# A change to a kernel

A Trainium2 kernel in raw Bass. Each change is traced through the code before it is run; then its result is given, and at the end why.

## The inputs

From the reference program:

~~~python
kernel_name = 'mk_conv_preact_d2_conv_nchw256_r4_8675ad'
~~~

The reference program's inputs, by name, type and shape:

~~~text
x: float32 [32, 64, 56, 56]
L0_conv_weight: float32 [64, 64, 3, 3]
L0_conv_scale: float32 [64]
L1_conv_v_reduce: float32 [16, 64]
L1_conv_g_reduce: float32 [16]
L1_conv_b_reduce: float32 [16]
L1_conv_bn_gamma: float32 [16]
L1_conv_bn_beta: float32 [16]
L1_conv_bn_mean: float32 [16]
L1_conv_bn_var: float32 [16]
L1_conv_v_span: float32 [784, 16]
L1_conv_g_span: float32 [784]
L1_conv_b_span: float32 [784]
~~~

## The kernel

This version passes the check below. Parts that the changes do not touch are left out, as marked.

~~~python
from contextlib import ExitStack
import concourse.bass as bass
from concourse import mybir
F32 = mybir.dt.float32
F16 = mybir.dt.float16
BF16 = mybir.dt.bfloat16
U32 = mybir.dt.uint32
ALU = mybir.AluOpType
ACT = mybir.ActivationFunctionType
AX = mybir.AxisListType
B, C, H, W = 32, 64, 56, 56
PAIRS = B // 2
HW = H * W
GROUPS, GC = 16, 4
O = 16
HALVES, OH = 2, 8
K, PAD = 7, 3
TAPS = K * K
PY, PX = 4, 2
POS = PY * PX
IY, IX = PY + K - 1, PX + K - 1
PLANES = (((0, 0, 0, 7), (0, 1, 1, 7), (0, 2, 2, 7), (0, 3, 3, 7), (0, 4, 4, 7),
           (1, 0, 5, 7), (1, 1, 6, 7), (1, 2, 112, 1)),
          tuple((0, a, a, 7) for a in range(5)) + ((1, 3, 5, 7), (1, 4, 6, 7)))
COPIED_PLANES = 5
JY, JX = H // PY, 4
J = JY * JX
E = W // (PX * JX)
N = J * 8
GP = GROUPS // 2
ORDER = (0, 2, 4, 6, 1, 3, 5, 7)
UNITS = E * GP
CY, XW = 32, 64
COLS = 2 * XW
PART = 2 * CY * C
CR = 8
CHUNKS = H // CR
CW = CR * W
XS, WS = 256.0, 1024.0
EPS = 1e-5
TINY = 1e-30
C_ID, C_SEL = 0, 128
C_G = C_SEL + POS * 384
C_E = C_G + 128
C_R = C_E + 48
C_M = C_R + 256
C_N = C_M + 2
P_SCALE, P_G, P_B, P_GAMMA, P_BETA, P_MEAN, P_VAR, P_VT = range(8)
P_ROW = P_VT + O
P_CONV = P_ROW + C
P_N = P_CONV + 9 * C
FIRST_LOADS, LOADS, ZEROS = 16 * 3, 16 * 6, 4
XLOAD, STORE = 16 * 8, 16 * 8
FIRSTLOAD, SECONDLOAD = 16 * 8, 16 * 2
COPY = JY * 128
DWRITE = 16 * 2
SPREAD = 16 * 16
STAT0_AT, MEAN_AT = 7, 5
CONV_AT = {11: 0, 12: 1, 14: 2, 17: 3}
OUT1_AT = {19: 0, 20: 1}
STAT1_AT, STAT2_AT = 21, 23
GROUP_AT, VARIANCE_AT, AFFINE_AT = 19, 21, 22
T_AT = {28: 0, 30: 1, 34: 2, 36: 3}
RED_AT = {37: 0, 38: 1}
OUT0_AT = {46: 0, 49: 1}
ARRANGE1_AT, ARRANGE0_AT = 13, 43
SUMS_B, BIAS, SUMS_A, ROWS_AT = 3, 6, 7, 7
COPY_AT = {0: 0, 1: 1, 2: 2, 3: 3}
def turns(pairs):
    order = [("conv", 0, k) for k in range(4)] + [("sel", 0, k) for k in range(4)]
    order += [("t", 0, k) for k in range(4)] + [("red", 0, k) for k in range(2)]
    for p in range(pairs):
        for n in range(UNITS):
            order.append(("unit", p, n))
            if p + 1 < pairs and n in CONV_AT:
                order.append(("conv", p + 1, CONV_AT[n]))
            if p > 0 and n in OUT1_AT:
                order.append(("out", p - 1, 2 + OUT1_AT[n]))
            if p + 1 < pairs and n in T_AT:
                order.append(("t", p + 1, T_AT[n]))
            if p + 1 < pairs and n in RED_AT:
                order.append(("red", p + 1, RED_AT[n]))
            if n in OUT0_AT:
                order.append(("out", p, OUT0_AT[n]))
    return order + [("out", pairs - 1, 2), ("out", pairs - 1, 3)]
def build(nc, x, consts, params, span, gb_all, out, pairs=PAIRS):
    xv = x.rearrange("(p b) (g c) h w -> p b c g (h w)", b=2, c=GC)
    ov = out.rearrange("(p b) (g c) h w -> p b c g (h w)", b=2, c=GC)
    TURNS = turns(pairs)
    TURN = {t: i for i, t in enumerate(TURNS)}
    EALL = pairs * E
    with ExitStack() as ctx:
        def sb(name, shape, dt=F32):
            return ctx.enter_context(nc.sbuf_tensor(name, shape, dt))
        def sem(name):
            return ctx.enter_context(nc.semaphore(name))
# ... lines 97 to 99 left out
        wbias = sb("wbias", [128, 2, GROUPS, 32], F16)
# ... lines 101 to 104 left out
        R = sb("relu", [128, 2, HALVES, 2 * HW // POS])
        prod = sb("prod", [128, 2, HALVES, N])
        folded = sb("folded", [128, 8, N])
        osb = sb("osb", [128, N])
        U = sb("rows", [128, GROUPS, JY, 8])
        V = sb("blocks", [128, JY, GROUPS, 8])
        rsum = V[:].rearrange("p y g n -> p (y g n)")[:, 0:PX * 2 * HW // POS].rearrange("p (x n) -> p x n", x=PX)
        ident = sb("ident", [128, 128])
        gmat = sb("gmat", [128, 128])
        esum = sb("esum", [128, 48])
        back = sb("back", [128, 2, 128])
        convw = sb("convw", [128, 9, 128], BF16)
        wred = sb("wred", [128, 2, 32])
        mask = sb("mask", [128, 2])
        scale = sb("scale", [128, 1])
        red_scale = sb("red_scale", [128, 1])
        red_bias = sb("red_bias", [128, 1])
        alpha = sb("alpha", [128, 1])
        sm = sb("small", [128, 64])
        rowsums = sb("rowsums", [128, H])
        bn = sb("bn", [128, CHUNKS, 6])
        mv = sb("mv", [128, 2])
        Ybank = [ctx.enter_context(nc.psum_tensor(f"ybank{i}", [128, 2, 512], F32)) for i in range(3)]
        Obank = ctx.enter_context(nc.psum_tensor("obank", [128, 512], F32))
        Mbank = ctx.enter_context(nc.psum_tensor("mbank", [128, 512], F32))
        D = nc.dram_tensor("parts_dram", (2, 2, 128, PART), F16, kind="Internal").ap()
        G = nc.dram_tensor("sums_dram", (2, 128, N), F32, kind="Internal").ap()
        first_loaded = sem("first_loaded")
# ... lines 133 to 143 left out
        x_loaded = sem("x_loaded")
        stored = sem("stored")
        part_ready = sem("part_ready")
        sum_ready = sem("sum_ready")
        stat_ready = sem("stat_ready")
        stat_read = sem("stat_read")
        nmean_ready = sem("nmean_ready")
        sgn_ready = sem("sgn_ready")
        conv_ready = sem("conv_ready")
        conv_added = sem("conv_added")
        stats_ready = sem("stats_ready")
        var_ready = sem("var_ready")
        std_ready = sem("std_ready")
        affine_ready = sem("affine_ready")
# ... lines 158 to 169 left out
        prod_done = sem("prod_done")
        fold_done = sem("fold_done")
        osum_done = sem("osum_done")
        o_read = sem("o_read")
# ... lines 174 to 178 left out
        def bank(kind, p, k):
            return Ybank[TURN[kind, p, k] % 3]
        def read_by(kind, p, k):
            return {"unit": (prod_done, UNITS * p + k + 1), "conv": (conv_added, 4 * p + k + 1),
                    "sel": (sel_read, k + 1), "t": (low_done, 4 * p + k + 1), "red": (r_done, 2 * p + k + 1),
                    "out": (out_added, 4 * p + k + 1)}[kind]
        def image(p):
            return xs[:, p % 3, :].rearrange("p (h w) -> p h w", w=W)
        xn4 = xn[:].rearrange("p (cy x y) -> p cy x y", x=XW, y=2)
        Ev = parts[:].rearrange("m l s (y n) -> m l s y n", y=2)
        def by_chunk(k):
            return range(2 * k, min(2 * k + 2, CHUNKS))
        tmp = X1[:].rearrange("p a n -> p (a n)").bitcast(F32)
        tmp16 = X1[:].rearrange("p a n -> p (a n)")
        t_sel = tmp[0:TAPS, 0:POS * 384]
# ... lines 194 to 206 left out
        t_b16 = tmp16[0:TAPS, 20032:20064].rearrange("t (l n) -> t l n", l=2)
        def col(i):
            return sm[:, i:i + 1]
        (S_SUM, S_NMEAN, S_GM, S_D, S_T, S_VE, S_SD, S_Y, S_U, S_RS, S_NB) = range(11)
        def cols(i, n):
            return sm[:, i:i + n]
        s_squares, s_roots, s_inverse, s_scratch = cols(20, 2), cols(22, 2), cols(24, 2), cols(26, 2)
        block = ctx.enter_context(nc.Block())
        @block.sync
        def _(sp):
            def load(p):
                for b in range(2):
                    for c in range(GC):
                        sp.dma_start(xs[4 * b + c:128:8, p % 3, :], xv[p][b][c]).then_inc(x_loaded, 16)
            def store(p):
                sp.wait_ge(out_added, 4 * (p + 1))
                for b in range(2):
                    for c in range(GC):
                        sp.dma_start(ov[p][b][c], xs[4 * b + c:128:8, p % 3, :]).then_inc(stored, 16)
            def parts_out(p, k):
                sp.wait_ge(low_done, 4 * p + k + 1)
                if p > 0:
                    sp.wait_ge(d_written[k], DWRITE * p)
                for l in range(2):
                    sp.dma_start(D[p % 2, l].rearrange("m (y h n) -> m y h n", y=2, h=4)[:, :, k, :],
                                 Ev[:, l, k % 2]).then_inc(d_written[k], 16)
            def plane(e, l, a):
                p = e // E
                first = ((p % 2) * 2 + l) * 128 * PART + 4 * JX * (e % E) * PART
                return bass.AP(tensor=D.tensor, offset=first + (a % 2) * (CY // 2) * 128 + (a // 2) * 128,
                               ap=[[PART, 16], [4 * PART, JX], [1, JY * 128]])
            def first_stack(e):
                if e >= 3:
                    sp.wait_ge(y_ready, GP * (e - 2))
                    sp.wait_ge(first_in[e % 3], FIRSTLOAD * (e // 3))
                for k in range(4):
                    sp.wait_ge(d_written[k], DWRITE * (e // E + 1))
                for l, a, row, step in PLANES[0]:
                    sp.dma_start(X1[row:row + 15 * step + 1:step, e % 3, :],
                                 plane(e, l, a)).then_inc(first_in[e % 3], 16)
            def second_stack(e):
                sp.wait_ge(copied, JX * (e + 1))
                if e >= 2:
                    sp.wait_ge(second_in[e % 2], SECONDLOAD * (e // 2))
                for l, a, row, step in PLANES[1][COPIED_PLANES:]:
                    sp.dma_start(X2[row:row + 15 * step + 1:step, e % 2, :],
                                 plane(e, l, a)).then_inc(second_in[e % 2], 16)
            def spread(p):
                sp.wait_ge(r_done, 2 * (p + 1))
                if p >= 2:
                    sp.wait_ge(prod_done, UNITS * (p - 1))
                for t in range(2):
                    for dy in range(PY):
                        for h in range(HALVES):
                            sp.dma_start(R[64 * t + 16 * dy:64 * t + 16 * dy + 16, p % 2, h, :],
                                         rsum[32 * dy + OH * h:32 * dy + OH * h + OH].rearrange("o x n -> o (x n)")
                                         ).then_inc(r_spread, 16)
            sp.dma_start(gmat[:], consts[:, C_G:C_E]).then_inc(first_loaded, 16)
            sp.dma_start(t_par, params).then_inc(first_loaded, 16)
            sp.dma_start(mask[:], consts[:, C_M:C_N]).then_inc(first_loaded, 16)
            load(0)
            for dst, src in ((t_span, span), (t_gb, gb_all.broadcast_to((128, 2 * TAPS * GROUPS))),
                             (t_sel, consts[0:TAPS, C_SEL:C_G]), (ident[:], consts[:, C_ID:C_ID + 128]),
                             (esum[:], consts[:, C_E:C_R]),
                             (back[:].rearrange("p a b -> p (a b)"), consts[:, C_R:C_M])):
                sp.dma_start(dst, src).then_inc(setup_loaded, 16)
            sp.wait_ge(x_loaded, XLOAD)
            if pairs > 1:
                load(1)
            for k in range(4):
                parts_out(0, k)
            sp.wait_ge(bsel_read, 2)
            sp.wait_ge(sel_read, 4)
            sp.wait_ge(convw_ready, 2)
            sp.wait_ge(zeroed, ZEROS)
            first_stack(0)
            spread(0)
# ... lines 284 to 310 left out
        def _(pool):
            pool.memset(sgn[:].rearrange("p h w -> p (h w)").bitcast(U32), 0).then_inc(zeroed, 1)
            pool.memset(xn[:].bitcast(U32), 0).then_inc(zeroed, 1)
            pool.memset(wbias[:].rearrange("p a b c -> p (a b c)").bitcast(U32), 0).then_inc(zeroed, 1)
            pool.memset(wred[:].rearrange("p a b -> p (a b)").bitcast(U32), 0).then_inc(zeroed, 1)
            for u in range(UNITS * pairs):
                pool.wait_ge(prod_done, u + 1)
                if u >= 8:
                    pool.wait_ge(osum_done, (u - 8) // 4 + 1)
                pool.tensor_tensor(folded[:, u % 8, :], prod[:, u % 2, 0, :], prod[:, u % 2, 1, :],
                                   ALU.add).then_inc(fold_done, 1)
        @block.scalar
        def _(act):
# ... lines 324 to 328 left out
            def setup_roots():
                act.wait_ge(setup_sqrt_in, 1)
                act.activation(t_rt, t_ss, ACT.Sqrt).then_inc(setup_sqrt_out, 1)
                act.activation(s_roots, s_squares, ACT.Sqrt).then_inc(setup_sqrt_out, 1)
            def sign(p):
                act.wait_ge(nmean_ready, p + 1)
                if p > 0:
                    act.wait_ge(conv_ready, 4 * p)
                act.activation(sgn[:, 1:H + 1, 1:W + 1], image(p), ACT.Sign,
                               bias=col(S_NMEAN)).then_inc(sgn_ready, 1)
            def root(p):
                act.wait_ge(var_ready, p + 1)
                act.activation(col(S_SD), col(S_VE), ACT.Sqrt).then_inc(std_ready, 1)
            def normalize(p):
                act.wait_ge(affine_ready, p + 1)
                rows2 = image(p).rearrange("p (k y) w -> p k y w", y=2)
                for y in range(2):
                    act.activation(xn4[:, 1 + y:1 + y + H // 2, PAD:PAD + W, 1 - y], rows2[:, :, y, :], ACT.Identity,
                                   bias=col(S_NB), scale=col(S_RS)).then_inc(xn_ready, 1)
            def high(p, k):
                act.wait_ge(t_ready, 4 * p + k + 1)
                if 4 * p + k >= 2:
                    before = 4 * p + k - 2
                    act.wait_ge(d_written[before % 4], DWRITE * (before // 4 + 1))
                act.activation(Ev[:, 0, k % 2], bank("t", p, k)[:], ACT.Copy).then_inc(high_done, 1)
            def relu(p, k):
                act.wait_ge(r_ready, 2 * p + k + 1)
                if p > 0:
                    act.wait_ge(r_spread, SPREAD * p)
                if p >= 2:
                    act.wait_ge(out_ready, 4 * (p - 1))
                act.activation(rsum[:, k, :].rearrange("m (n b) -> m b n", b=2),
                               bank("red", p, k)[:, :, 0:HW // POS],
                               ACT.Relu, bias=red_bias[:], scale=red_scale[:]).then_inc(r_done, 1)
            def gather(e):
                act.wait_ge(osum_done, 2 * (e + 1))
                if e > 0:
                    act.wait_ge(sums_written, 16 * e)
                act.activation(osb[:], Obank[:, 0:N], ACT.Copy, scale=alpha[:]).then_inc(o_read, 1)
                act.wait_ge(o_read, e + 1)
                if e >= 2:
                    act.wait_ge(rows_in, 16 * (e - 1))
                act.dma_start(G[e % 2], osb[:]).then_inc(sums_written, 16)
            def copy_high(e, j):
                act.wait_ge(first_in[e % 3], FIRSTLOAD * (e // 3 + 1))
                if e >= 2:
                    act.wait_ge(y_ready, GP * (e - 1))
                at = slice(COPY * j, COPY * (j + 1))
                act.activation(X2[:, e % 2, at], X1[:, e % 3, at], ACT.Copy).then_inc(copied, 1)
            def rows(e):
                p, eo = e // E, e % E % 4
                group = 2 * p + (e % E) // 4
                act.wait_ge(sums_written, 16 * (e + 1))
                if group > 0:
                    act.wait_ge(arranged, group)
                if e > 0:
                    act.wait_ge(rows_in, 16 * e)
                src = bass.AP(tensor=G.tensor, offset=(e % 2) * 128 * N, ap=[[JY * 8, 32], [8 * N, 16], [1, JY * 8]])
                act.dma_start(U[32 * eo:32 * eo + 32].rearrange("m g y n -> m g (y n)"), src).then_inc(rows_in, 16)
            def arrange(group):
                p, rows = group // 2, (128, 96)[group % 2]
                act.wait_ge(rows_in, 16 * (E * p + (4, 7)[group % 2]))
                if group > 0:
                    act.wait_ge(out_ready, 2 * group)
                act.wait_ge(r_spread, SPREAD * min(p + 1 + (group % 2 == 0), pairs))
                act.activation(V[0:rows].rearrange("m y g n -> m g y n"), U[0:rows], ACT.Copy).then_inc(arranged, 1)
# ... lines 395 to 406 left out
            for p in range(pairs):
                more = p + 1 < pairs
                for n in range(UNITS):
# ... lines 410 to 417 left out
                        copy_high(e + 1, COPY_AT[n % GP])
                    if n % GP == ROWS_AT and e > 0:
                        rows(e - 1)
                    if more and n == STAT0_AT:
                        sign(p + 1)
                    if more and n == STAT2_AT:
                        root(p + 1)
                        normalize(p + 1)
                    if p > 0 and n == ARRANGE1_AT:
                        arrange(2 * p - 1)
                    if n == ARRANGE0_AT:
# ... lines 429 to 433 left out
        def _(pe):
            def turn(kind, p, k):
                i = TURN[kind, p, k]
                if i >= 3:
                    pe.wait_ge(*read_by(*TURNS[i - 3]))
            def stat(p, n):
                if n == 0:
                    pe.wait_ge(sum_ready, p + 1)
                    rhs = col(S_SUM)
                else:
                    pe.wait_ge(stats_ready, 2 * p + n)
                    rhs = mv[:, 0:1] if n == 1 else col(S_T)
                if 3 * p + n > 0:
                    pe.wait_ge(stat_read, 3 * p + n)
                pe.matmul(Mbank[:, 0:1], gmat[:], rhs, start=True, stop=True).then_inc(stat_ready, 1)
            def conv(p, k):
                turn("conv", p, k)
                if k == 0:
                    pe.wait_ge(sgn_ready, p + 1)
                for i, row in enumerate(by_chunk(k)):
                    for tap in range(9):
                        dh, dw = tap // 3, tap % 3
                        mm = pe.matmul(bank("conv", p, k)[:, i, 0:CW], convw[:, tap, :],
                                       sgn[:, CR * row + dh:CR * row + dh + CR, dw:dw + W],
                                       start=(tap == 0), stop=(tap == 8))
                mm.then_inc(conv_ready, 1)
            def select(k):
                turn("sel", 0, k)
                for i in range(2):
                    at, sel = bank("sel", 0, k), t_sel16[:, 2 * k + i]
                    pe.matmul(at[:, i, 0:256], sel[:, 0, :], t_w16[:, 0, :], start=True, stop=True)
                    pe.matmul(at[:, i, 256:512], sel[:, 1, :], t_w16[:, 0, :], start=True, stop=False)
                    mm = pe.matmul(at[:, i, 256:512], sel[:, 2, :], t_w16[:, 1, :], start=False, stop=True)
                mm.then_inc(sel_ready, 1)
            def select_bias():
                for pos in range(POS):
                    sel, n = t_sel16[:, pos], 32 * pos
                    pe.matmul(Obank[:, n:n + 16], sel[:, 0, :], t_b16[:, 0, :], start=True, stop=True)
                    pe.matmul(Obank[:, n + 16:n + 32], sel[:, 1, :], t_b16[:, 0, :], start=True, stop=False)
                    mm = pe.matmul(Obank[:, n + 16:n + 32], sel[:, 2, :], t_b16[:, 1, :], start=False, stop=True)
                mm.then_inc(bsel_ready, 1)
            def transposes(p, k):
                turn("t", p, k)
                if k == 0:
                    pe.wait_ge(xn_ready, 2 * (p + 1))
                for y in range(2):
                    for h in range(4):
                        cy = 2 * (4 * k + h) + y
                        mm = pe.transpose(bank("t", p, k)[:, y, 128 * h:128 * h + 128],
                                          xn[:, COLS * cy:COLS * cy + COLS], ident[:])
                mm.then_inc(t_ready, 1)
            def reduce(p, k):
                turn("red", p, k)
                for b in range(2):
                    for dy in range(PY):
                        cy, yp = (dy + PAD) // 2, (dy + PAD) % 2
                        rhs = xn4[:, cy:cy + 2 * JY - 1:2, k + PAD:k + PAD + W - 1:2, yp].rearrange("p y x -> p x y")
                        mm = pe.matmul(bank("red", p, k)[32 * dy:32 * dy + 32, b, 0:HW // POS], wred[:, b, :], rhs,
                                       start=True, stop=True)
                mm.then_inc(r_ready, 1)
            def of_group(e, stack, g):
                at = (X1[:, e % 3, :], X2[:, e % 2, :])[stack]
                return at.rearrange("k (j g n) -> k g j n", g=GROUPS, n=8)[:, g]
            def taps(p, n):
# ... lines 498 to 503 left out
                for h in range(HALVES):
                    for stack in range(2):
                        for t in range(2):
                            g = 2 * gp + t
                            mm = pe.matmul(bank("unit", p, n)[64 * t:64 * t + 64, h, 0:N],
                                           wspan[:, stack, g, h, :], of_group(e, stack, g),
                                           start=(stack == 0), stop=(stack == 1))
                mm.then_inc(y_ready, 1)
            def bias(e, stack):
                if stack == 0 and e > 0:
                    pe.wait_ge(o_read, e)
                for i in range(4):
                    for t in range(4):
                        g = 4 * t + i
                        pe.matmul(Obank[32 * t:32 * t + 32, 0:N], wbias[:, stack, g, :],
                                  of_group(e, stack, g), start=(stack == 0 and i == 0), stop=False)
            def sums(e, half):
                pe.wait_ge(fold_done, GP * e + 4 * (half + 1))
                for i in range(4):
                    gp = ORDER[4 * half + i]
                    mm = pe.matmul(Obank[32 * (gp // 2):32 * (gp // 2) + 32, 0:N],
                                   esum[:, 16 - 16 * (gp % 2):48 - 16 * (gp % 2)], folded[:, 4 * half + i, :],
                                   start=False, stop=(half == 1))
                mm.then_inc(osum_done, 1)
            def outputs(p, k):
                turn("out", p, k)
                group, part = k // 2, k % 2
                rows, blocks = (128, 96)[group], (4, 3)[part]
                if part == 0:
                    pe.wait_ge(arranged, 2 * p + group + 1)
                for i in range(2):
                    for n in range(blocks):
                        by = 8 * part + blocks * i + n
                        mm = pe.transpose(bank("out", p, k)[:, i, rows * n:rows * (n + 1)],
                                          V[0:rows, by].rearrange("m g n -> m (g n)"), back[0:rows, group, 0:rows])
                mm.then_inc(out_ready, 1)
            pe.wait_ge(first_loaded, FIRST_LOADS)
            stat(0, 0)
            pe.wait_ge(convw_ready, 2)
            for k in range(4):
                conv(0, k)
            stat(0, 1)
            stat(0, 2)
            pe.wait_ge(taps_ready, 1)
            for k in range(4):
                select(k)
            select_bias()
            pe.wait_ge(setup_loaded, LOADS)
            for k in range(4):
                transposes(0, k)
# ... lines 554 to 556 left out
            for p in range(pairs):
                more = p + 1 < pairs
                for n in range(UNITS):
# ... lines 560 to 565 left out
                        bias(e, 1)
                    if i == SUMS_A:
                        sums(e, 0)
                    if more and n == STAT0_AT:
                        stat(p + 1, 0)
                    if more and n in CONV_AT:
                        conv(p + 1, CONV_AT[n])
                    if p > 0 and n in OUT1_AT:
                        outputs(p - 1, 2 + OUT1_AT[n])
                    if more and n == STAT1_AT:
                        stat(p + 1, 1)
                    if more and n == STAT2_AT:
                        stat(p + 1, 2)
                    if more and n in T_AT:
                        transposes(p + 1, T_AT[n])
                    if more and n in RED_AT:
# ... lines 582 to 588 left out
        def _(dve):
            links = [0]
            def link(ins):
                links[0] += 1
                ins.then_inc(chain, 1)
                dve.wait_ge(chain, links[0])
            def inv_root(y, v, root, u):
                link(dve.reciprocal(y, root))
                link(dve.tensor_tensor(u, y, y, ALU.mult))
                link(dve.tensor_tensor(u, u, v, ALU.mult))
                link(dve.tensor_scalar(u, u, -0.5, 1.5, ALU.mult, ALU.add))
                link(dve.tensor_tensor(y, y, u, ALU.mult))
            def split(high, low, src):
                link(dve.tensor_copy(high, src))
                link(dve.tensor_tensor(low, src, high, ALU.subtract))
            sv = t_span[:, 0:GROUPS * O]
            def squares():
                dve.wait_ge(first_loaded, FIRST_LOADS)
                dve.wait_ge(setup_loaded, LOADS)
                link(dve.tensor_copy(scale[:], t_par[:, P_SCALE:P_SCALE + 1]))
                link(dve.tensor_tensor(t_sq, sv, sv, ALU.mult))
                link(dve.tensor_reduce(t_ss, t_sq.rearrange("t (g o) -> t g o", o=O), AX.X, ALU.add))
                vrow = t_par[:, P_ROW:P_ROW + C]
                link(dve.tensor_tensor(t_row, vrow, vrow, ALU.mult))
                link(dve.tensor_reduce(s_squares[:, 0:1], t_row, AX.X, ALU.add))
                link(dve.tensor_scalar(s_squares[:, 1:2], t_par[:, P_VAR:P_VAR + 1], EPS, None, ALU.add))
                dve.tensor_copy(col(54), s_squares[:, 1:2]).then_inc(setup_sqrt_in, 1)
            def largest():
                link(dve.tensor_copy(t_sel16.rearrange("t p s n -> t (p s n)"), t_sel))
                link(dve.tensor_reduce(col(40), t_gb, AX.X, ALU.max, apply_absolute_value=True))
                link(dve.tensor_scalar(col(40), col(40), TINY, None, ALU.max))
                link(dve.reciprocal(col(41), col(40)))
                link(dve.tensor_scalar(alpha[:], col(40), 1.0 / (XS * WS), None, ALU.mult))
            def setup():
                dve.wait_ge(setup_sqrt_out, 2)
                inv_root(t_rs, t_ss, t_rt, t_u)
                inv_root(s_inverse, s_squares, s_roots, s_scratch)
                gs, bs = t_span[:, GROUPS * O:GROUPS * (O + 1)], t_span[:, GROUPS * (O + 1):GROUPS * (O + 2)]
                link(dve.tensor_scalar(t_u, gs, sm[0:TAPS, 41:42], WS, ALU.mult, ALU.mult))
                link(dve.tensor_tensor(t_u, t_u, t_rs, ALU.mult))
                link(dve.tensor_tensor(t_w.rearrange("t (g o) -> t g o", o=O), sv.rearrange("t (g o) -> t g o", o=O),
                                       t_u.unsqueeze(2).broadcast_to((TAPS, GROUPS, O)), ALU.mult))
                link(dve.tensor_scalar(t_b, bs, sm[0:TAPS, 41:42], WS, ALU.mult, ALU.mult))
                split(t_w16[:, 0, :], t_w16[:, 1, :], t_w)
                split(t_b16[:, 0, :], t_b16[:, 1, :], t_b)
                for b in range(2):
                    link(dve.tensor_scalar(wred[:, b, 0:O], t_par[:, P_VT:P_VT + O], mask[:, b:b + 1], None, ALU.mult))
                def par(i):
                    return t_par[:, i:i + 1]
                norm, deviation = s_inverse[:, 0:1], s_inverse[:, 1:2]
                u, v, w = col(50), col(51), col(52)
                link(dve.tensor_tensor(u, par(P_GAMMA), deviation, ALU.mult))
                link(dve.tensor_tensor(v, par(P_G), norm, ALU.mult))
                link(dve.tensor_tensor(v, v, u, ALU.mult))
                link(dve.tensor_scalar(red_scale[:], v, 1.0 / XS, None, ALU.mult))
                link(dve.tensor_tensor(w, par(P_B), par(P_MEAN), ALU.subtract))
                link(dve.tensor_tensor(w, w, u, ALU.mult))
                link(dve.tensor_tensor(red_bias[:], w, par(P_BETA), ALU.add))
                dve.tensor_copy(col(53), w).then_inc(taps_ready, 1)
                for k in range(4):
                    dve.wait_ge(sel_ready, k + 1)
                    dve.tensor_copy(
                        wspan[:, :, :, :, 16 * k:16 * k + 16].rearrange("k l g h (o x) -> k (l g h) o x", x=2),
                        bank("sel", 0, k)[:].rearrange("k x (n o) -> k n o x", o=OH)).then_inc(sel_read, 1)
                dve.wait_ge(bsel_ready, 1)
                for l in range(2):
                    at = wbias[:, l].rearrange("k (a r) n -> k a (r n)", r=4)
                    for r in range(4):
                        cp = dve.tensor_copy(
                            at[:, :, 40 * r:40 * r + 8],
                            Obank[:, 0:256].rearrange("k (p l a r) -> k l r a p", l=2, a=4, r=4)[:, l, r])
                    cp.then_inc(bsel_read, 1)
            def totals(p, k):
                if k == 0:
                    dve.wait_ge(x_loaded, XLOAD * (p + 1))
                dve.tensor_reduce(rowsums[:, H // 4 * k:H // 4 * (k + 1)], image(p)[:, H // 4 * k:H // 4 * (k + 1), :],
                                  AX.X, ALU.add).then_inc(part_ready, 1)
                if k == 3:
                    dve.wait_ge(part_ready, 4 * (p + 1))
                    dve.tensor_reduce(col(S_SUM), rowsums[:], AX.X, ALU.add).then_inc(sum_ready, 1)
            def negative_mean(p):
                dve.wait_ge(stat_ready, 3 * p + 1)
                dve.tensor_scalar(col(S_NMEAN), Mbank[:, 0:1], -1.0 / HW, None, ALU.mult).then_inc(stat_read, 1)
                dve.wait_ge(stat_read, 3 * p + 1)
                dve.tensor_copy(col(12), col(S_NMEAN)).then_inc(nmean_ready, 1)
            def chunks(p, k):
                rows = by_chunk(k)
                many = len(rows)
                at = xs[:, p % 3, CW * rows[0]:CW * (rows[-1] + 1)].rearrange("p (k n) -> p k n", k=many)
                dve.wait_ge(conv_ready, 4 * p + k + 1)
                dve.scalar_tensor_tensor(at, bank("conv", p, k)[:, 0:many, 0:CW], scale[:], at, ALU.mult,
                                         ALU.add).then_inc(conv_added, 1)
                dve.wait_ge(conv_added, 4 * p + k + 1)
                for i, row in enumerate(rows):
                    link(dve.bn_stats(bn[:, row, :], at[:, i, :]))
                if k == 3:
                    dve.bn_aggr(mv[:], bn[:].rearrange("p a b -> p (a b)")).then_inc(stats_ready, 1)
            def group_mean(p):
                dve.wait_ge(stat_ready, 3 * p + 2)
                dve.wait_ge(stats_ready, 2 * p + 1)
                link(dve.tensor_copy(col(S_GM), Mbank[:, 0:1]))
                link(dve.tensor_tensor(col(S_D), mv[:, 0:1], col(S_GM), ALU.subtract))
                link(dve.tensor_tensor(col(S_U), col(S_D), col(S_D), ALU.mult))
                dve.tensor_tensor(col(S_T), col(S_U), mv[:, 1:2], ALU.add).then_inc(stats_ready, 1)
                dve.wait_ge(stats_ready, 2 * (p + 1))
                dve.tensor_copy(col(13), col(S_T)).then_inc(stat_read, 1)
            def variance(p):
                dve.wait_ge(stat_ready, 3 * p + 3)
                link(dve.tensor_scalar(col(S_VE), Mbank[:, 0:1], EPS, None, ALU.add))
                dve.tensor_copy(col(15), col(S_VE)).then_inc(var_ready, 1)
            def affine(p):
                dve.wait_ge(std_ready, p + 1)
                inv_root(col(S_Y), col(S_VE), col(S_SD), col(S_U))
                link(dve.tensor_scalar(col(S_RS), col(S_Y), XS, None, ALU.mult))
                link(dve.tensor_tensor(col(16), col(S_GM), col(S_RS), ALU.mult))
                link(dve.tensor_scalar(col(S_NB), col(16), -1.0, None, ALU.mult))
                dve.tensor_copy(col(17), col(S_NB)).then_inc(affine_ready, 1)
                dve.tensor_copy(col(18), col(S_NB)).then_inc(stat_read, 1)
            def low(p, k):
                dve.wait_ge(high_done, 4 * p + k + 1)
                def at(l):
                    return Ev[:, l, k % 2]
                dve.tensor_tensor(at(1), bank("t", p, k)[:], at(0), ALU.subtract).then_inc(low_done, 1)
            def product(p, n):
                u, e = UNITS * p + n, n // GP
                dve.wait_ge(y_ready, u + 1)
                if n == 0:
                    dve.wait_ge(r_spread, SPREAD * (p + 1))
                if u >= 2:
                    dve.wait_ge(fold_done, u - 1)
                dve.tensor_tensor(
                    prod[:, u % 2].rearrange("m h (n c) -> m h n c", c=GC),
                    bank("unit", p, n)[:, :, 0:N].rearrange("m h (n c) -> m h n c", c=GC),
                    R[:, p % 2, :, 2 * J * e:2 * J * (e + 1)].unsqueeze(3).broadcast_to((128, HALVES, 2 * J, GC)),
                    ALU.mult).then_inc(prod_done, 1)
            def added(p, k):
                group, part = k // 2, k % 2
                width, blocks = (32, 24)[group], (4, 3)[part]
                dve.wait_ge(out_ready, 4 * p + k + 1)
                rows = image(p)[:, 32 * part:32 * part + 8 * blocks, 32 * group:32 * group + width].rearrange(
                    "p (i r) x -> p i r x", i=2)
                dve.tensor_tensor(rows, bank("out", p, k)[:, :, 0:4 * blocks * width].rearrange(
                    "p i (r x) -> p i r x", x=width), rows, ALU.add).then_inc(out_added, 1)
            for k in range(4):
                totals(0, k)
            negative_mean(0)
            dve.wait_ge(zeroed, ZEROS)
            squares()
            largest()
            for k in range(4):
                chunks(0, k)
            group_mean(0)
            variance(0)
            affine(0)
            setup()
            for k in range(4):
                low(0, k)
            for p in range(pairs):
                more = p + 1 < pairs
                for n in range(UNITS):
# ... lines 749 to 756 left out
                    if p > 0 and n in OUT1_AT:
                        added(p - 1, 2 + OUT1_AT[n])
                    if more:
                        if n == GROUP_AT:
                            group_mean(p + 1)
                        if n == VARIANCE_AT:
                            variance(p + 1)
                        if n == AFFINE_AT:
# ... lines 765 to 771 left out
def constants():
# ... lines 773 to 783 left out
                        if 0 <= ky < K and 0 <= kx < K:
                            c[ky * K + kx, C_SEL + 384 * pos + 128 * sel + row + step * r] = 1
    for m in range(128):
        c[m, C_G + m // 2 * 2:C_G + m // 2 * 2 + 2] = 0.5
        c[m, C_E + 16 + 8 * (m // 64) + 2 * (m % 64 // 16) + m % 2] = 1
        c[m, C_M + m // 4 % 2] = 1
    for group, width in enumerate((32, 24)):
# ... lines 791 to 794 left out
def layouts(w, scale, v_reduce, per_o, v_span, g_span, b_span):
# ... lines 796 to 799 left out
    for i, v in enumerate(per_o):
        p[:, P_G + i] = np.tile(v, 8)
    p[:, P_VT:P_VT + O] = v_reduce.T[at]
    p[:, P_ROW:P_CONV] = np.tile(v_reduce, (8, 1))
# ... lines 804 to 808 left out
def inputs_of(x, L0_conv_weight, L0_conv_scale, L1_conv_v_reduce, L1_conv_g_reduce, L1_conv_b_reduce,
              L1_conv_bn_gamma, L1_conv_bn_beta, L1_conv_bn_mean, L1_conv_bn_var, L1_conv_v_span,
              L1_conv_g_span, L1_conv_b_span):
    import numpy as np
    per_o = [np.asarray(a) for a in (L1_conv_g_reduce, L1_conv_b_reduce, L1_conv_bn_gamma, L1_conv_bn_beta,
                                     L1_conv_bn_mean, L1_conv_bn_var)]
    p, span, gb = layouts(np.asarray(L0_conv_weight), np.asarray(L0_conv_scale), np.asarray(L1_conv_v_reduce),
                          per_o, np.asarray(L1_conv_v_span), np.asarray(L1_conv_g_span), np.asarray(L1_conv_b_span))
    return {"x_dram": np.ascontiguousarray(x), "consts_dram": constants(), "params_dram": p, "span_dram": span,
            "gb_dram": gb}
def kernel(**inputs):
    import concourse.bacc as bacc
    from concourse.bass_utils import run_bass_kernel_spmd
    arrays = inputs_of(**inputs)
    nc = bacc.Bacc("TRN2", target_bir_lowering=False, num_devices=1)
    ins = [nc.dram_tensor(n, a.shape, mybir.dt.from_np(a.dtype), kind="ExternalInput").ap() for n, a in arrays.items()]
    out = nc.dram_tensor("out_dram", (B, C, H, W), F32, kind="ExternalOutput").ap()
    build(nc, *ins, out)
    r = run_bass_kernel_spmd(nc, [arrays], core_ids=[0])
    return r.results[0]["out_dram"]
~~~

## The check

Each version is built for the chip and then run in the instruction-level simulator with its race detector on. The run must end, and the outputs must be finite and agree with the reference within bounds. A version can fail by a data race, a semaphore race, a deadlock, NaN or inf, wrong values, a read of memory that it has not written, or a refusal by the build. The simulator fills memory that was never written with NaN and refuses most reads of bytes that still belong to an earlier tile. The race detector takes semaphore waits and drains, with what follows from them, as order. Queue order serves between TensorE's matmuls and transposes, except in the row-tile case below; on another engine it does not order a compute instruction's write after an earlier compute instruction's read, whatever the distance. It also counts as data races, when nothing orders them, two engines on one PSUM bank and 32-partition quadrant, reads included; two matmuls from different row tiles of one tiling mode into one bank and quadrant; and two Pool instructions in which different Q7 cores both read or both write the same 16 partitions, the cores being counted from each operand's start partition. A wait on an engine's compute instruction covers its earlier compute instructions. Most reads of SBUF or PSUM bytes last written under another tensor's name are refused, padding included.

## Change 1, to the kernel above

~~~diff
--- before.py
+++ after.py
@@ -14,6 +14,7 @@
 GROUPS, GC = 16, 4
 O = 16
 HALVES, OH = 2, 8
+OTHER = [i ^ 1 for i in range(32)]
 K, PAD = 7, 3
 TAPS = K * K
 PY, PX = 4, 2
@@ -40,8 +41,7 @@
 EPS = 1e-5
 TINY = 1e-30
 C_ID, C_SEL = 0, 128
-C_G = C_SEL + POS * 384
-C_E = C_G + 128
+C_E = C_SEL + POS * 384
 C_R = C_E + 48
 C_M = C_R + 256
 C_N = C_M + 2
@@ -49,21 +49,21 @@
 P_ROW = P_VT + O
 P_CONV = P_ROW + C
 P_N = P_CONV + 9 * C
-FIRST_LOADS, LOADS, ZEROS = 16 * 3, 16 * 6, 4
+FIRST_LOADS, LOADS, ZEROS = 16 * 2, 16 * 6, 4
 XLOAD, STORE = 16 * 8, 16 * 8
 FIRSTLOAD, SECONDLOAD = 16 * 8, 16 * 2
 COPY = JY * 128
 DWRITE = 16 * 2
 SPREAD = 16 * 16
-STAT0_AT, MEAN_AT = 7, 5
+MEAN_AT, SIGN_AT = 4, 5
 CONV_AT = {11: 0, 12: 1, 14: 2, 17: 3}
 OUT1_AT = {19: 0, 20: 1}
-STAT1_AT, STAT2_AT = 21, 23
-GROUP_AT, VARIANCE_AT, AFFINE_AT = 19, 21, 22
+VARIANCE_AT, AFFINE_AT = 18, 20
+ROOT_AT, NORMAL_AT = 18, 21
 T_AT = {28: 0, 30: 1, 34: 2, 36: 3}
 RED_AT = {37: 0, 38: 1}
-OUT0_AT = {46: 0, 49: 1}
-ARRANGE1_AT, ARRANGE0_AT = 13, 43
+OUT0_AT = {50: 0, 53: 1}
+ARRANGE1_AT, ARRANGE0_AT = 13, 46
 SUMS_B, BIAS, SUMS_A, ROWS_AT = 3, 6, 7, 7
 COPY_AT = {0: 0, 1: 1, 2: 2, 3: 3}
 def turns(pairs):
@@ -110,7 +110,6 @@
         V = sb("blocks", [128, JY, GROUPS, 8])
         rsum = V[:].rearrange("p y g n -> p (y g n)")[:, 0:PX * 2 * HW // POS].rearrange("p (x n) -> p x n", x=PX)
         ident = sb("ident", [128, 128])
-        gmat = sb("gmat", [128, 128])
         esum = sb("esum", [128, 48])
         back = sb("back", [128, 2, 128])
         convw = sb("convw", [128, 9, 128], BF16)
@@ -125,8 +124,7 @@
         bn = sb("bn", [128, CHUNKS, 6])
         mv = sb("mv", [128, 2])
         Ybank = [ctx.enter_context(nc.psum_tensor(f"ybank{i}", [128, 2, 512], F32)) for i in range(3)]
-        Obank = ctx.enter_context(nc.psum_tensor("obank", [128, 512], F32))
-        Mbank = ctx.enter_context(nc.psum_tensor("mbank", [128, 512], F32))
+        Obank = [ctx.enter_context(nc.psum_tensor(f"obank{i}", [128, 512], F32)) for i in range(2)]
         D = nc.dram_tensor("parts_dram", (2, 2, 128, PART), F16, kind="Internal").ap()
         G = nc.dram_tensor("sums_dram", (2, 128, N), F32, kind="Internal").ap()
         first_loaded = sem("first_loaded")
@@ -144,14 +142,10 @@
         x_loaded = sem("x_loaded")
         stored = sem("stored")
         part_ready = sem("part_ready")
-        sum_ready = sem("sum_ready")
-        stat_ready = sem("stat_ready")
-        stat_read = sem("stat_read")
         nmean_ready = sem("nmean_ready")
         sgn_ready = sem("sgn_ready")
         conv_ready = sem("conv_ready")
         conv_added = sem("conv_added")
-        stats_ready = sem("stats_ready")
         var_ready = sem("var_ready")
         std_ready = sem("std_ready")
         affine_ready = sem("affine_ready")
@@ -208,6 +202,7 @@
         def col(i):
             return sm[:, i:i + 1]
         (S_SUM, S_NMEAN, S_GM, S_D, S_T, S_VE, S_SD, S_Y, S_U, S_RS, S_NB) = range(11)
+        other, both = sm[:, 30:32], sm[:, 32:34]
         def cols(i, n):
             return sm[:, i:i + n]
         s_squares, s_roots, s_inverse, s_scratch = cols(20, 2), cols(22, 2), cols(24, 2), cols(26, 2)
@@ -261,12 +256,11 @@
                             sp.dma_start(R[64 * t + 16 * dy:64 * t + 16 * dy + 16, p % 2, h, :],
                                          rsum[32 * dy + OH * h:32 * dy + OH * h + OH].rearrange("o x n -> o (x n)")
                                          ).then_inc(r_spread, 16)
-            sp.dma_start(gmat[:], consts[:, C_G:C_E]).then_inc(first_loaded, 16)
             sp.dma_start(t_par, params).then_inc(first_loaded, 16)
             sp.dma_start(mask[:], consts[:, C_M:C_N]).then_inc(first_loaded, 16)
             load(0)
             for dst, src in ((t_span, span), (t_gb, gb_all.broadcast_to((128, 2 * TAPS * GROUPS))),
-                             (t_sel, consts[0:TAPS, C_SEL:C_G]), (ident[:], consts[:, C_ID:C_ID + 128]),
+                             (t_sel, consts[0:TAPS, C_SEL:C_E]), (ident[:], consts[:, C_ID:C_ID + 128]),
                              (esum[:], consts[:, C_E:C_R]),
                              (back[:].rearrange("p a b -> p (a b)"), consts[:, C_R:C_M])):
                 sp.dma_start(dst, src).then_inc(setup_loaded, 16)
@@ -364,7 +358,7 @@
                 act.wait_ge(osum_done, 2 * (e + 1))
                 if e > 0:
                     act.wait_ge(sums_written, 16 * e)
-                act.activation(osb[:], Obank[:, 0:N], ACT.Copy, scale=alpha[:]).then_inc(o_read, 1)
+                act.activation(osb[:], Obank[e % 2][:, 0:N], ACT.Copy, scale=alpha[:]).then_inc(o_read, 1)
                 act.wait_ge(o_read, e + 1)
                 if e >= 2:
                     act.wait_ge(rows_in, 16 * (e - 1))
@@ -418,10 +412,11 @@
                         copy_high(e + 1, COPY_AT[n % GP])
                     if n % GP == ROWS_AT and e > 0:
                         rows(e - 1)
-                    if more and n == STAT0_AT:
+                    if more and n == SIGN_AT:
                         sign(p + 1)
-                    if more and n == STAT2_AT:
+                    if more and n == ROOT_AT:
                         root(p + 1)
+                    if more and n == NORMAL_AT:
                         normalize(p + 1)
                     if p > 0 and n == ARRANGE1_AT:
                         arrange(2 * p - 1)
@@ -436,16 +431,6 @@
                 i = TURN[kind, p, k]
                 if i >= 3:
                     pe.wait_ge(*read_by(*TURNS[i - 3]))
-            def stat(p, n):
-                if n == 0:
-                    pe.wait_ge(sum_ready, p + 1)
-                    rhs = col(S_SUM)
-                else:
-                    pe.wait_ge(stats_ready, 2 * p + n)
-                    rhs = mv[:, 0:1] if n == 1 else col(S_T)
-                if 3 * p + n > 0:
-                    pe.wait_ge(stat_read, 3 * p + n)
-                pe.matmul(Mbank[:, 0:1], gmat[:], rhs, start=True, stop=True).then_inc(stat_ready, 1)
             def conv(p, k):
                 turn("conv", p, k)
                 if k == 0:
@@ -468,9 +453,9 @@
             def select_bias():
                 for pos in range(POS):
                     sel, n = t_sel16[:, pos], 32 * pos
-                    pe.matmul(Obank[:, n:n + 16], sel[:, 0, :], t_b16[:, 0, :], start=True, stop=True)
-                    pe.matmul(Obank[:, n + 16:n + 32], sel[:, 1, :], t_b16[:, 0, :], start=True, stop=False)
-                    mm = pe.matmul(Obank[:, n + 16:n + 32], sel[:, 2, :], t_b16[:, 1, :], start=False, stop=True)
+                    pe.matmul(Obank[0][:, n:n + 16], sel[:, 0, :], t_b16[:, 0, :], start=True, stop=True)
+                    pe.matmul(Obank[0][:, n + 16:n + 32], sel[:, 1, :], t_b16[:, 0, :], start=True, stop=False)
+                    mm = pe.matmul(Obank[0][:, n + 16:n + 32], sel[:, 2, :], t_b16[:, 1, :], start=False, stop=True)
                 mm.then_inc(bsel_ready, 1)
             def transposes(p, k):
                 turn("t", p, k)
@@ -510,18 +495,18 @@
                                            start=(stack == 0), stop=(stack == 1))
                 mm.then_inc(y_ready, 1)
             def bias(e, stack):
-                if stack == 0 and e > 0:
-                    pe.wait_ge(o_read, e)
+                if stack == 0 and e >= 2:
+                    pe.wait_ge(o_read, e - 1)
                 for i in range(4):
                     for t in range(4):
                         g = 4 * t + i
-                        pe.matmul(Obank[32 * t:32 * t + 32, 0:N], wbias[:, stack, g, :],
+                        pe.matmul(Obank[e % 2][32 * t:32 * t + 32, 0:N], wbias[:, stack, g, :],
                                   of_group(e, stack, g), start=(stack == 0 and i == 0), stop=False)
             def sums(e, half):
                 pe.wait_ge(fold_done, GP * e + 4 * (half + 1))
                 for i in range(4):
                     gp = ORDER[4 * half + i]
-                    mm = pe.matmul(Obank[32 * (gp // 2):32 * (gp // 2) + 32, 0:N],
+                    mm = pe.matmul(Obank[e % 2][32 * (gp // 2):32 * (gp // 2) + 32, 0:N],
                                    esum[:, 16 - 16 * (gp % 2):48 - 16 * (gp % 2)], folded[:, 4 * half + i, :],
                                    start=False, stop=(half == 1))
                 mm.then_inc(osum_done, 1)
@@ -537,13 +522,9 @@
                         mm = pe.transpose(bank("out", p, k)[:, i, rows * n:rows * (n + 1)],
                                           V[0:rows, by].rearrange("m g n -> m (g n)"), back[0:rows, group, 0:rows])
                 mm.then_inc(out_ready, 1)
-            pe.wait_ge(first_loaded, FIRST_LOADS)
-            stat(0, 0)
             pe.wait_ge(convw_ready, 2)
             for k in range(4):
                 conv(0, k)
-            stat(0, 1)
-            stat(0, 2)
             pe.wait_ge(taps_ready, 1)
             for k in range(4):
                 select(k)
@@ -566,16 +547,10 @@
                         bias(e, 1)
                     if i == SUMS_A:
                         sums(e, 0)
-                    if more and n == STAT0_AT:
-                        stat(p + 1, 0)
                     if more and n in CONV_AT:
                         conv(p + 1, CONV_AT[n])
                     if p > 0 and n in OUT1_AT:
                         outputs(p - 1, 2 + OUT1_AT[n])
-                    if more and n == STAT1_AT:
-                        stat(p + 1, 1)
-                    if more and n == STAT2_AT:
-                        stat(p + 1, 2)
                     if more and n in T_AT:
                         transposes(p + 1, T_AT[n])
                     if more and n in RED_AT:
@@ -656,7 +631,7 @@
                     for r in range(4):
                         cp = dve.tensor_copy(
                             at[:, :, 40 * r:40 * r + 8],
-                            Obank[:, 0:256].rearrange("k (p l a r) -> k l r a p", l=2, a=4, r=4)[:, l, r])
+                            Obank[0][:, 0:256].rearrange("k (p l a r) -> k l r a p", l=2, a=4, r=4)[:, l, r])
                     cp.then_inc(bsel_read, 1)
             def totals(p, k):
                 if k == 0:
@@ -665,12 +640,11 @@
                                   AX.X, ALU.add).then_inc(part_ready, 1)
                 if k == 3:
                     dve.wait_ge(part_ready, 4 * (p + 1))
-                    dve.tensor_reduce(col(S_SUM), rowsums[:], AX.X, ALU.add).then_inc(sum_ready, 1)
+                    link(dve.tensor_reduce(col(S_SUM), rowsums[:], AX.X, ALU.add))
             def negative_mean(p):
-                dve.wait_ge(stat_ready, 3 * p + 1)
-                dve.tensor_scalar(col(S_NMEAN), Mbank[:, 0:1], -1.0 / HW, None, ALU.mult).then_inc(stat_read, 1)
-                dve.wait_ge(stat_read, 3 * p + 1)
-                dve.tensor_copy(col(12), col(S_NMEAN)).then_inc(nmean_ready, 1)
+                link(dve.stream_shuffle(other[:, 0:1], col(S_SUM), OTHER))
+                link(dve.tensor_tensor(both[:, 0:1], col(S_SUM), other[:, 0:1], ALU.add))
+                dve.tensor_scalar(col(S_NMEAN), both[:, 0:1], -0.5 / HW, None, ALU.mult).then_inc(nmean_ready, 1)
             def chunks(p, k):
                 rows = by_chunk(k)
                 many = len(rows)
@@ -682,20 +656,17 @@
                 for i, row in enumerate(rows):
                     link(dve.bn_stats(bn[:, row, :], at[:, i, :]))
                 if k == 3:
-                    dve.bn_aggr(mv[:], bn[:].rearrange("p a b -> p (a b)")).then_inc(stats_ready, 1)
-            def group_mean(p):
-                dve.wait_ge(stat_ready, 3 * p + 2)
-                dve.wait_ge(stats_ready, 2 * p + 1)
-                link(dve.tensor_copy(col(S_GM), Mbank[:, 0:1]))
-                link(dve.tensor_tensor(col(S_D), mv[:, 0:1], col(S_GM), ALU.subtract))
+                    link(dve.bn_aggr(mv[:], bn[:].rearrange("p a b -> p (a b)")))
+            def variance(p):
+                link(dve.stream_shuffle(other, mv[:], OTHER))
+                link(dve.tensor_tensor(both, mv[:], other, ALU.add))
+                link(dve.tensor_tensor(col(S_D), mv[:, 0:1], other[:, 0:1], ALU.subtract))
                 link(dve.tensor_tensor(col(S_U), col(S_D), col(S_D), ALU.mult))
-                dve.tensor_tensor(col(S_T), col(S_U), mv[:, 1:2], ALU.add).then_inc(stats_ready, 1)
-                dve.wait_ge(stats_ready, 2 * (p + 1))
-                dve.tensor_copy(col(13), col(S_T)).then_inc(stat_read, 1)
-            def variance(p):
-                dve.wait_ge(stat_ready, 3 * p + 3)
-                link(dve.tensor_scalar(col(S_VE), Mbank[:, 0:1], EPS, None, ALU.add))
-                dve.tensor_copy(col(15), col(S_VE)).then_inc(var_ready, 1)
+                link(dve.tensor_scalar(col(S_T), both[:, 1:2], 0.5, EPS, ALU.mult, ALU.add))
+                link(dve.tensor_scalar(col(S_GM), both[:, 0:1], 0.5, None, ALU.mult))
+                link(dve.tensor_scalar(col(S_U), col(S_U), 0.25, None, ALU.mult))
+                dve.tensor_tensor(col(S_VE), col(S_T), col(S_U), ALU.add).then_inc(var_ready, 1)
+                dve.wait_ge(var_ready, p + 1)
             def affine(p):
                 dve.wait_ge(std_ready, p + 1)
                 inv_root(col(S_Y), col(S_VE), col(S_SD), col(S_U))
@@ -703,7 +674,6 @@
                 link(dve.tensor_tensor(col(16), col(S_GM), col(S_RS), ALU.mult))
                 link(dve.tensor_scalar(col(S_NB), col(16), -1.0, None, ALU.mult))
                 dve.tensor_copy(col(17), col(S_NB)).then_inc(affine_ready, 1)
-                dve.tensor_copy(col(18), col(S_NB)).then_inc(stat_read, 1)
             def low(p, k):
                 dve.wait_ge(high_done, 4 * p + k + 1)
                 def at(l):
@@ -737,7 +707,6 @@
             largest()
             for k in range(4):
                 chunks(0, k)
-            group_mean(0)
             variance(0)
             affine(0)
             setup()
@@ -757,8 +726,6 @@
                     if p > 0 and n in OUT1_AT:
                         added(p - 1, 2 + OUT1_AT[n])
                     if more:
-                        if n == GROUP_AT:
-                            group_mean(p + 1)
                         if n == VARIANCE_AT:
                             variance(p + 1)
                         if n == AFFINE_AT:
@@ -784,7 +751,6 @@
                         if 0 <= ky < K and 0 <= kx < K:
                             c[ky * K + kx, C_SEL + 384 * pos + 128 * sel + row + step * r] = 1
     for m in range(128):
-        c[m, C_G + m // 2 * 2:C_G + m // 2 * 2 + 2] = 0.5
         c[m, C_E + 16 + 8 * (m // 64) + 2 * (m % 64 // 16) + m % 2] = 1
         c[m, C_M + m // 4 % 2] = 1
     for group, width in enumerate((32, 24)):
~~~

### Trace

**Step 1. Hunks in order.**
- `OTHER` is new: `i ^ 1` over 32 entries. `C_G` goes, so `C_E = C_SEL + POS * 384`.
- `FIRST_LOADS` goes from 48 to 32. `MEAN_AT` 5 to 4, `SIGN_AT` 5, `VARIANCE_AT` 18, `AFFINE_AT` 20, `ROOT_AT` 18, `NORMAL_AT` 21, `OUT0_AT` 50/53, `ARRANGE0_AT` 46.
- `gmat` and `Mbank` go; `Obank` becomes two tensors.
- `sum_ready`, `stat_ready`, `stat_read`, `stats_ready` go.
- `other` = columns 30-31 and `both` = 32-33 of `sm`.
- SP: the gmat load goes and the `t_sel` source slice changes.
- ACT: `gather` reads `Obank[e % 2]`; sign, root and normalize move.
- PE: `stat` goes; `select_bias`, `bias`, `sums` are indexed; `bias` waits `o_read >= e - 1` from e = 2.
- DVE: `totals`, `negative_mean`, `chunks`, `variance`, `affine` use links and `stream_shuffle`; `group_mean` goes.
- `constants` drops the C_G line.

**Step 2. Space and constants.** PSUM: `Ybank` takes 3 x 2 = 6 banks of 2 KiB and `Obank` 2, which makes exactly 8. SBUF shrinks. `consts[0:TAPS, C_SEL:C_E]` is 8 * 384 columns, the shape of `t_sel`. The bodies of `constants` and `layouts` are partly left out; the printed offsets are all symbolic. Two DMAs now add 32 to `first_loaded`, equal to `FIRST_LOADS`. A third would hang nothing and is gone; `LOADS` still counts six.

**Step 3. Is the pair mean the same?** The removed matrix gave rows m//2*2 and the next one 0.5 each. `OTHER` swaps 0 with 1, 2 with 3, up to 30 with 31, and no pair crosses a 32-partition quadrant. Since the swap is its own inverse, direction does not matter. Mean: (S + S') * (-0.5/HW) equals the old 0.5 * (S + S') * (-1/HW). Variance: `S_T` = 0.5(v + v') + EPS and `S_U` = 0.25(m - m')². With M = (m + m')/2, the old sum was the average of v + (m - M)², and each (m - M)² is (m - m')²/4. They agree, and EPS enters once. `S_GM` = 0.5(m + m').

**Step 4. Read-after-write on DVE.** The Trainium skill's VectorE page says the DRAIN does not make a same-engine read after write safe. `S_SUM` is written under `link`; the shuffle and the add are linked; `S_NMEAN` carries `nmean_ready`, and DVE has no following reader. In `variance`, each intermediate is linked, and the last write of `S_VE` is followed by `dve.wait_ge(var_ready, p + 1)`, before `inv_root` reads it. `bn_aggr` is linked before the shuffle of `mv`. Every new read has a wait.

**Step 5. Write-after-read on DVE.** `negative_mean`'s last instruction reads `both[:, 0:1]` without a link. The next write of `both` is in `variance`. Between them `chunks` runs `link(dve.bn_stats(...))`, whose wait covers earlier DVE instructions, and so it closes. `other` is rewritten in `negative_mean(p+1)`, but its readers in `variance` are linked. `rowsums` is read by a linked reduce. `S_NB` is read by an unlinked copy into column 17; its next write follows many links.

**Step 6. New operands.** `other`, `both` and `mv` all start at partition 0, fp32, in SBUF, so no quadrant differs. Columns 30-33 avoid 20-27, 40, 41, 50-54. `stream_shuffle` takes a 32-entry permutation over 128 partitions, the skill's 32-way form. `other[:, 0:1]` is a `[128, 1]` output matched by `col(S_SUM)`, and `other` is `[128, 2]` matched by `mv[:]`.

**Step 7. Orders the removed stat waits carried.**
- `S_NMEAN` rewritten for p+1 while ACT's `sign(p)` reads it? DVE passed `conv_ready` for pair p, and PE's conv k = 0 waited `sgn_ready >= p + 1`. Ordered.
- `S_VE` rewritten while `root(p)` reads? `affine(p)` waited `std_ready >= p + 1`.
- `S_SD` rewritten by `root(p+1)` while DVE reads? It waits `var_ready >= p + 2`, set after `affine(p)`.
- `S_RS`, `S_NB` rewritten while `normalize(p)` reads? `affine(p+1)` waits `std_ready`, on an ACT instruction later than `normalize(p)`.
- `xn` rewritten by `normalize(p+1)` while PE's `reduce(p)` reads? `affine_ready` follows `chunks(p+1, 3)`, which waits for conv(p+1, 3), later on PE than `reduce(p)` at n = 37, 38 of the prior trip.
- PE's `first_loaded` wait served `gmat`. `convw` is still awaited by `convw_ready >= 2`; its builder is left out.

**Step 8. Obank by hand.** e = 0: bank 0, after `select_bias`. DVE's reads of that bank end with `bsel_read`; PE's wait on it falls in left-out lines and is unaltered by the diff. e = 1: bank 1, unused before, no wait, `start` at i = 0 in each of four quadrants. e = 2: bank 0, waits `o_read >= 1`, that is gather(0) finished. e = 3: waits 2. The last, e = 111 (pairs 16, E 7), waits 110, which covers gather(109) on the same bank. `gather(e)` beside `bias(e+1)` touches different banks. `sums(e, half)` accumulates into `Obank[e % 2]`, the bank its own bias opened, and `gather(e)` waits `2 * (e + 1)`.

**Step 9. Does dropping o_read for e = 1 free X1 or X2 too early?** Those slots are released by `y_ready`, not `o_read`. The bias at i = 6 stands ahead of unit 7, whose increment covers it.

**Step 10. Deadlock, trip for pair p+1.** DVE means at n = 4, ACT signs at 5, PE convolves from 11 to 17. ACT at 18 waits `var_ready`. DVE's variance at 18 needs product 18 and chunks 3. Unit 18 belongs to e = 2, whose copies ACT made at n = 8 to 11. Pool at u = 16 needs `osum_done >= 3`, given by PE at n = 7, 11 and 15. DVE's affine at 20 needs the root of 18; ACT's normalize at 21 needs affine; transposes start at 28. No cycle. The exact slot of `totals` and `chunks` on DVE is left out. With four totals, MEAN_AT = 4 needs k = 3 traced earlier; nothing printed contradicts that.

**Step 11. Arrange moved to 46.** `rows(3)` issues at n = 39. `rows(4)` issues at n = 47 and waits `arranged >= 2p + 1`; ACT reaches `arrange(2p)` at 46, just ahead, so it is met. PE's `outputs(p, 0)` at 50 follows. `r_spread` for p+1 comes from relu near 38. Near the end turns run u50, out0, u51, u52, u53: u53 needs `added(p, 0)`, whose own wait is on out0. `turns` uses the same `OUT0_AT`. `arrange(2p+1)` at n = 13 of the next trip waits `out_ready >= 4p + 2`, given at n = 53.

**Step 12. Weighing.** No printed line yields a fault. The riskiest new access is the unwaited write of `Obank[1]` at e = 1 together with reuse at e = 2, closed by `pe.wait_ge(o_read, e - 1)`. Next is the `both` reuse, closed by the links in `chunks`. The remaining doubt is the unseen slot of the fourth `totals` against `MEAN_AT`. The forecast is a pass.

Verdict before the run: it passes the check (chance of passing: 87 in 100).

### Result

The version passed the check.

## Why change 1 passed

A near version failed with a data race:

~~~text
PsumBankConflict: PSUM bank conflict (core 0): PE WRITE(ybank0) and the earlier DVE READ(ybank0) both use PSUM bank 1, partitions 0-31, and nothing orders them: the earlier instruction is DVE instruction #138 and engine PE is only synchronized with DVE instructions through #137.
Prior Instruction I-24841 : DVE TensorTensor wait:S[fold_done]>=20 out=[dt.float32@prod_set+896:[[1792, 128], [1, 896]]] in=[dt.float32@ybank0_set:[[1024, 128], [512, 2], [1, 448]], dt.float32@relu_set+224:[[3136, 128], [784, 2], [1, 112], [0, 4]]] op=AluOpType.mult  update:S[prod_done]++1
[cut]
~~~

From that version to this one (the hunks that bear on the fault; 13 others are left out):

~~~diff
--- before.py
+++ after.py
@@ -56,9 +56,9 @@
 DWRITE = 16 * 2
 SPREAD = 16 * 16
-STAT0_AT, MEAN_AT = 7, 5
+MEAN_AT, SIGN_AT = 4, 5
 CONV_AT = {11: 0, 12: 1, 14: 2, 17: 3}
 OUT1_AT = {19: 0, 20: 1}
-STAT1_AT, STAT2_AT = 21, 23
-GROUP_AT, VARIANCE_AT, AFFINE_AT = 19, 21, 22
+VARIANCE_AT, AFFINE_AT = 18, 20
+ROOT_AT, NORMAL_AT = 18, 21
 T_AT = {28: 0, 30: 1, 34: 2, 36: 3}
 RED_AT = {37: 0, 38: 1}
@@ -127,5 +126,4 @@
         Ybank = [ctx.enter_context(nc.psum_tensor(f"ybank{i}", [128, 2, 512], F32)) for i in range(3)]
         Obank = [ctx.enter_context(nc.psum_tensor(f"obank{i}", [128, 512], F32)) for i in range(2)]
-        Mcol = Ybank[0][:, 1, N:N + 1]
         D = nc.dram_tensor("parts_dram", (2, 2, 128, PART), F16, kind="Internal").ap()
         G = nc.dram_tensor("sums_dram", (2, 128, N), F32, kind="Internal").ap()
@@ -437,14 +432,4 @@
                 if i >= 3:
                     pe.wait_ge(*read_by(*TURNS[i - 3]))
-            def stat(p, n):
-                if n == 0:
-                    pe.wait_ge(sum_ready, p + 1)
-                    rhs = col(S_SUM)
-                else:
-                    pe.wait_ge(stats_ready, 2 * p + n)
-                    rhs = mv[:, 0:1] if n == 1 else col(S_T)
-                if 3 * p + n > 0:
-                    pe.wait_ge(stat_read, 3 * p + n)
-                pe.matmul(Mcol, gmat[:], rhs, start=True, stop=True).then_inc(stat_ready, 1)
             def conv(p, k):
                 turn("conv", p, k)
@@ -567,14 +548,8 @@
                     if i == SUMS_A:
                         sums(e, 0)
-                    if more and n == STAT0_AT:
-                        stat(p + 1, 0)
                     if more and n in CONV_AT:
                         conv(p + 1, CONV_AT[n])
                     if p > 0 and n in OUT1_AT:
                         outputs(p - 1, 2 + OUT1_AT[n])
-                    if more and n == STAT1_AT:
-                        stat(p + 1, 1)
-                    if more and n == STAT2_AT:
-                        stat(p + 1, 2)
                     if more and n in T_AT:
                         transposes(p + 1, T_AT[n])
@@ -666,10 +641,9 @@
                 if k == 3:
                     dve.wait_ge(part_ready, 4 * (p + 1))
-                    dve.tensor_reduce(col(S_SUM), rowsums[:], AX.X, ALU.add).then_inc(sum_ready, 1)
+                    link(dve.tensor_reduce(col(S_SUM), rowsums[:], AX.X, ALU.add))
             def negative_mean(p):
-                dve.wait_ge(stat_ready, 3 * p + 1)
-                dve.tensor_scalar(col(S_NMEAN), Mcol, -1.0 / HW, None, ALU.mult).then_inc(stat_read, 1)
-                dve.wait_ge(stat_read, 3 * p + 1)
-                dve.tensor_copy(col(12), col(S_NMEAN)).then_inc(nmean_ready, 1)
+                link(dve.stream_shuffle(other[:, 0:1], col(S_SUM), OTHER))
+                link(dve.tensor_tensor(both[:, 0:1], col(S_SUM), other[:, 0:1], ALU.add))
+                dve.tensor_scalar(col(S_NMEAN), both[:, 0:1], -0.5 / HW, None, ALU.mult).then_inc(nmean_ready, 1)
             def chunks(p, k):
                 rows = by_chunk(k)
@@ -683,18 +657,15 @@
                     link(dve.bn_stats(bn[:, row, :], at[:, i, :]))
                 if k == 3:
-                    dve.bn_aggr(mv[:], bn[:].rearrange("p a b -> p (a b)")).then_inc(stats_ready, 1)
-            def group_mean(p):
-                dve.wait_ge(stat_ready, 3 * p + 2)
-                dve.wait_ge(stats_ready, 2 * p + 1)
-                link(dve.tensor_copy(col(S_GM), Mcol))
-                link(dve.tensor_tensor(col(S_D), mv[:, 0:1], col(S_GM), ALU.subtract))
+                    link(dve.bn_aggr(mv[:], bn[:].rearrange("p a b -> p (a b)")))
+            def variance(p):
+                link(dve.stream_shuffle(other, mv[:], OTHER))
+                link(dve.tensor_tensor(both, mv[:], other, ALU.add))
+                link(dve.tensor_tensor(col(S_D), mv[:, 0:1], other[:, 0:1], ALU.subtract))
                 link(dve.tensor_tensor(col(S_U), col(S_D), col(S_D), ALU.mult))
-                dve.tensor_tensor(col(S_T), col(S_U), mv[:, 1:2], ALU.add).then_inc(stats_ready, 1)
-                dve.wait_ge(stats_ready, 2 * (p + 1))
-                dve.tensor_copy(col(13), col(S_T)).then_inc(stat_read, 1)
-            def variance(p):
-                dve.wait_ge(stat_ready, 3 * p + 3)
-                link(dve.tensor_scalar(col(S_VE), Mcol, EPS, None, ALU.add))
-                dve.tensor_copy(col(15), col(S_VE)).then_inc(var_ready, 1)
+                link(dve.tensor_scalar(col(S_T), both[:, 1:2], 0.5, EPS, ALU.mult, ALU.add))
+                link(dve.tensor_scalar(col(S_GM), both[:, 0:1], 0.5, None, ALU.mult))
+                link(dve.tensor_scalar(col(S_U), col(S_U), 0.25, None, ALU.mult))
+                dve.tensor_tensor(col(S_VE), col(S_T), col(S_U), ALU.add).then_inc(var_ready, 1)
+                dve.wait_ge(var_ready, p + 1)
             def affine(p):
                 dve.wait_ge(std_ready, p + 1)
~~~

With `Obank` now a pair, `Ybank`'s six banks plus two fill all 8, so the old `Mbank` has no bank left. The near version put the statistics column in `Mcol = Ybank[0][:, 1, N:N + 1]`, and `stat` wrote it without calling `turn`.

The message's DVE instruction waits `fold_done>=20` and reads relu at +224, so it is `product(0, 21)`. Unit 21 has turn 14 + 21 + 4 = 39, and 39 % 3 = 0, which is `ybank0`. The PE writer's line is cut; likely it is `stat(1, 2)` at `STAT2_AT = 23`. Before it, unit 23 (turn 41) waited only for turn 38, unit 20, and the `stats_ready` and `stat_read` counts came from `group_mean` at 19. Neither covers `product(0, 21)`. The message states that PE is synchronized through #137, while the read is #138.

Deciding rule, from the check, the message and the Trainium skill's PSUM page: two engines on one bank and quadrant need an order, even at disjoint columns.

Here `link(dve.stream_shuffle(other, mv[:], OTHER))` and its kin form the pair sums in SBUF. The `stat` matmuls are gone, and the printed PE writers of `Ybank` call `turn` (`taps` is partly left out). The earlier kernel was protected by its separate `Mbank`.

On a chip. No chip run of this version is shown, and a pass in the simulator leaves that open.

The trace in hindsight. The forecast was right. Steps 2 and 3 carry it: 6 + 2 = 8 banks, and the shuffle reproduces the pair mean and variance in SBUF. Steps 4, 5 and 7 close the orders that the removed semaphores carried. Recounts agree: `bias` at e = 111 waits 110, Pool at u = 16 needs 3, and `rows(4)` at n = 47 waits `2p + 1`. Step 8's wait on `bsel_read`, step 9's place of `bias`, step 10's slots of `totals` and `chunks`, and step 7's builder of `convw` rested on left-out lines; the pass settles these for the simulator only. The trace checks the `turn` order of `Ybank` only around unit 53.

To carry over. When small results are moved out of a PSUM bank of their own, check that every matmul into the new bank waits for the last reader of that bank and quadrant, whichever columns are used, or that the work has left PSUM altogether.
